# Score tiles of the softmax statistics pass visited in an interleaved short and long order, with a separate sequence number for buffers and semaphores

A Trainium2 kernel in raw Bass, reviewed for correctness before it was run.

## The reference

~~~python
import numpy as np
import jax
import jax.numpy as jnp
def _softmax(x, axis=-1):
    return jax.nn.softmax(x, axis=axis)
def _gelu(x):
    return jax.nn.gelu(x, approximate=True)
def _silu(x):
    return jax.nn.silu(x)
def _sigmoid(x):
    return jax.nn.sigmoid(x)
def _layernorm(x, axis=-1, eps=1e-05):
    m = jnp.mean(x, axis=axis, keepdims=True)
    v = jnp.var(x, axis=axis, keepdims=True)
    return (x - m) / jnp.sqrt(v + eps)
def _scatter_add(tgt, idx, src, axis=0):
    return tgt.at[idx].add(src)
def _segment_sum(src, seg, n):
    return jax.ops.segment_sum(src, seg, n)
kernel_name = 'mk_macaron_d1_jaxref_r4_ecf8da'
def setup_inputs(seed: int=0):
    np.random.seed(seed)
    _w = jnp.asarray
    def _L0_attn_setup():
        import jax, jax.numpy as jnp
        import numpy as np
        B, T, C = (1, 1024, 512)
        H = 16
        D = C // H
        BLOCK = 64
        WINDOW = 256
        DILATION = 64
        GLOBAL_TOKENS = 128
        ROPE_BASE = 10000.0
        SCALE = 1.0 / np.sqrt(D)
        def _rope(x):
            t = jnp.arange(x.shape[2], dtype=jnp.float32)
            inv_freq = 1.0 / ROPE_BASE ** (jnp.arange(0, D, 2, dtype=jnp.float32) / D)
            freqs = jnp.outer(t, inv_freq)
            emb = jnp.concatenate([freqs, freqs], axis=-1)
            cos = jnp.cos(emb)[None, None].astype(x.dtype)
            sin = jnp.sin(emb)[None, None].astype(x.dtype)
            x1, x2 = jnp.split(x, 2, axis=-1)
            rot = jnp.concatenate([-x2, x1], axis=-1)
            return x * cos + rot * sin
        def _token_mask(seq_len):
            nb = (seq_len + BLOCK - 1) // BLOCK
            bp = jnp.arange(nb)
            qb, kb = (bp[:, None], bp[None, :])
            dist = qb - kb
            window_blocks = WINDOW // BLOCK
            window_mask = (dist >= 0) & (dist <= window_blocks)
            global_blocks = max(1, GLOBAL_TOKENS // BLOCK)
            global_mask = kb < global_blocks
            dilation_blocks = max(1, DILATION // BLOCK)
            dilated_mask = kb % dilation_blocks == 0
            causal_mask = kb <= qb
            block_mask = (window_mask | global_mask | dilated_mask) & causal_mask
            tok = jnp.repeat(jnp.repeat(block_mask, BLOCK, axis=0), BLOCK, axis=1)
            return tok[:seq_len, :seq_len]
        key = jax.random.key(seed)
        ks = jax.random.split(key, 5)
        x = jax.random.normal(ks[0], (B, T, C), dtype=jnp.float32)
        w_q = jax.random.normal(ks[1], (C, C), dtype=jnp.float32) * 0.02
        w_k = jax.random.normal(ks[2], (C, C), dtype=jnp.float32) * 0.02
        w_v = jax.random.normal(ks[3], (C, C), dtype=jnp.float32) * 0.02
        w_o = jax.random.normal(ks[4], (C, C), dtype=jnp.float32) * 0.02
        return {'x': x, 'w_q': w_q, 'w_k': w_k, 'w_v': w_v, 'w_o': w_o}
    _L0_attn_in = _L0_attn_setup()
    def _L0_ffn_setup():
        import jax, jax.numpy as jnp
        import numpy as np
        LN_EPS = 1e-05
        Q_EPS = 1e-05
        def ternary_quantize(w):
            scale = jnp.mean(jnp.abs(w))
            return jnp.clip(jnp.round(w / (scale + Q_EPS)), -1.0, 1.0)
        def layernorm(x, gamma, beta):
            mu = jnp.mean(x, axis=-1, keepdims=True)
            var = jnp.mean(jnp.square(x - mu), axis=-1, keepdims=True)
            return (x - mu) * jax.lax.rsqrt(var + LN_EPS) * gamma + beta
        key = jax.random.key(seed)
        k_x, k_w = jax.random.split(key)
        B, S, D_IN, D_OUT = (4, 512, 512, 512)
        x = jax.random.normal(k_x, (B, S, D_IN), dtype=jnp.float32)
        std = np.sqrt(2.0 / D_OUT).astype(np.float32)
        weight = jax.random.normal(k_w, (D_OUT, D_IN), dtype=jnp.float32) * std
        bias = jnp.zeros((D_OUT,), dtype=jnp.float32)
        ln_gamma = jnp.ones((D_IN,), dtype=jnp.float32)
        ln_beta = jnp.zeros((D_IN,), dtype=jnp.float32)
        return {'x': x, 'weight': weight, 'bias': bias, 'ln_gamma': ln_gamma, 'ln_beta': ln_beta}
    _L0_ffn_in = _L0_ffn_setup()
    _d = {'L0_attn_x': _L0_attn_in['x'], 'L0_attn_w_q': _L0_attn_in['w_q'], 'L0_attn_w_k': _L0_attn_in['w_k'], 'L0_attn_w_v': _L0_attn_in['w_v'], 'L0_attn_w_o': _L0_attn_in['w_o'], 'L0_ffn_weight': _L0_ffn_in['weight'], 'L0_ffn_bias': _L0_ffn_in['bias'], 'L0_ffn_ln_gamma': _L0_ffn_in['ln_gamma'], 'L0_ffn_ln_beta': _L0_ffn_in['ln_beta']}
    _x0 = _d['L0_attn_x']
    _d['L0_attn_x'] = jax.random.normal(jax.random.fold_in(jax.random.key(seed), 1), (2, 1024, 512), dtype=_x0.dtype)
    del _x0
    return _d
def reference(L0_attn_x, L0_attn_w_q, L0_attn_w_k, L0_attn_w_v, L0_attn_w_o, L0_ffn_weight, L0_ffn_bias, L0_ffn_ln_gamma, L0_ffn_ln_beta):
    def _L0_attn_ref(x, w_q, w_k, w_v, w_o):
        import jax, jax.numpy as jnp
        import numpy as np
        B, T, C = (1, 1024, 512)
        H = 16
        D = C // H
        BLOCK = 64
        WINDOW = 256
        DILATION = 64
        GLOBAL_TOKENS = 128
        ROPE_BASE = 10000.0
        SCALE = 1.0 / np.sqrt(D)
        def _rope(x):
            t = jnp.arange(x.shape[2], dtype=jnp.float32)
            inv_freq = 1.0 / ROPE_BASE ** (jnp.arange(0, D, 2, dtype=jnp.float32) / D)
            freqs = jnp.outer(t, inv_freq)
            emb = jnp.concatenate([freqs, freqs], axis=-1)
            cos = jnp.cos(emb)[None, None].astype(x.dtype)
            sin = jnp.sin(emb)[None, None].astype(x.dtype)
            x1, x2 = jnp.split(x, 2, axis=-1)
            rot = jnp.concatenate([-x2, x1], axis=-1)
            return x * cos + rot * sin
        def _token_mask(seq_len):
            nb = (seq_len + BLOCK - 1) // BLOCK
            bp = jnp.arange(nb)
            qb, kb = (bp[:, None], bp[None, :])
            dist = qb - kb
            window_blocks = WINDOW // BLOCK
            window_mask = (dist >= 0) & (dist <= window_blocks)
            global_blocks = max(1, GLOBAL_TOKENS // BLOCK)
            global_mask = kb < global_blocks
            dilation_blocks = max(1, DILATION // BLOCK)
            dilated_mask = kb % dilation_blocks == 0
            causal_mask = kb <= qb
            block_mask = (window_mask | global_mask | dilated_mask) & causal_mask
            tok = jnp.repeat(jnp.repeat(block_mask, BLOCK, axis=0), BLOCK, axis=1)
            return tok[:seq_len, :seq_len]
        Bc, Tc, Cc = x.shape
        q = (x @ w_q.T).reshape(Bc, Tc, H, D).transpose(0, 2, 1, 3)
        k = (x @ w_k.T).reshape(Bc, Tc, H, D).transpose(0, 2, 1, 3)
        v = (x @ w_v.T).reshape(Bc, Tc, H, D).transpose(0, 2, 1, 3)
        q = _rope(q)
        k = _rope(k)
        scores = jnp.einsum('bhqd,bhkd->bhqk', q, k) * SCALE
        tok_mask = _token_mask(Tc)
        scores = jnp.where(tok_mask[None, None], scores, -jnp.inf)
        attn = jax.nn.softmax(scores, axis=-1)
        ctx = jnp.einsum('bhqk,bhkd->bhqd', attn, v)
        ctx = ctx.transpose(0, 2, 1, 3).reshape(Bc, Tc, Cc)
        return ctx @ w_o.T
    def _L0_ffn_ref(x, weight, bias, ln_gamma, ln_beta):
        import jax, jax.numpy as jnp
        import numpy as np
        LN_EPS = 1e-05
        Q_EPS = 1e-05
        def ternary_quantize(w):
            scale = jnp.mean(jnp.abs(w))
            return jnp.clip(jnp.round(w / (scale + Q_EPS)), -1.0, 1.0)
        def layernorm(x, gamma, beta):
            mu = jnp.mean(x, axis=-1, keepdims=True)
            var = jnp.mean(jnp.square(x - mu), axis=-1, keepdims=True)
            return (x - mu) * jax.lax.rsqrt(var + LN_EPS) * gamma + beta
        xn = layernorm(x, ln_gamma, ln_beta)
        w_q = ternary_quantize(weight)
        return jnp.einsum('bsi,oi->bso', xn, w_q) + bias
    x = L0_attn_x
    x = x + 0.5 * _L0_ffn_ref(_layernorm(x, axis=-1), L0_ffn_weight, L0_ffn_bias, L0_ffn_ln_gamma, L0_ffn_ln_beta)
    x = x + _L0_attn_ref(_layernorm(x, axis=-1), L0_attn_w_q, L0_attn_w_k, L0_attn_w_v, L0_attn_w_o)
    x = x + 0.5 * _L0_ffn_ref(_layernorm(x, axis=-1), L0_ffn_weight, L0_ffn_bias, L0_ffn_ln_gamma, L0_ffn_ln_beta)
    return x
_drawn_inputs = setup_inputs
def setup_inputs(seed=0):
    import zlib
    import numpy as np
    out = dict(_drawn_inputs(seed))
    spreads = {'L0_ffn_bias': (0.0, 0.8), 'L0_ffn_ln_gamma': (1.0, 0.2), 'L0_ffn_ln_beta': (0.0, 0.1)}
    factors = {'L0_attn_w_q': 8.0, 'L0_attn_w_k': 8.0, 'L0_attn_w_v': 8.0, 'L0_attn_w_o': 8.0}
    for name, (base, spread) in spreads.items():
        noise = np.random.default_rng([zlib.crc32(name.encode()), seed]).standard_normal(out[name].shape)
        drawn = base * np.exp(spread * noise) if base else spread * noise
        out[name] = jnp.asarray(drawn.astype(out[name].dtype))
    for name, factor in factors.items():
        out[name] = (out[name] * factor).astype(out[name].dtype)
    return out
~~~

## The kernel before

This version passed the check below.

~~~python
from contextlib import ExitStack
import concourse.bass as bass
from concourse import mybir
F32 = mybir.dt.float32
F16 = mybir.dt.float16
ALU = mybir.AluOpType
ACT = mybir.ActivationFunctionType
AX = mybir.AxisListType
BATCH, T, C, HEADS = 2, 1024, 512, 16
D = C // HEADS
P = 128
TILES = T // P
CC = C // P
HALF = 512
BLOCKS = T // HALF
GH = P // D
GROUPS = HEADS // GH
SETS = 3
LN_EPS = 1e-5
Q_EPS = 1e-5
W_SCALE = 64.0
QK_SCALE = 16.0
CTX_SCALE = 16.0
EXP_SCALE = float(D) ** -0.5 / (QK_SCALE * QK_SCALE)
LSE_ROW = 2048.0
MASK_ROW = 3 * D
LSE_FIRST = MASK_ROW + TILES
ROWS_A = LSE_FIRST
ROWS_B = LSE_FIRST + 3
STEPS = 48
A_TILES = GH * TILES
B_ORDER = [(half, j) for half in range(BLOCKS) for j in range(4 * half + 4)]
PROJ_AT = [10 * m for m in range(4)]
LSE_TR_AT = [18, 28, 38, 44]
LAST_STEP = STEPS * (GROUPS + 2) + 8
DVE_LINKS = 3 * TILES + 5 * HEADS
def macaron(nc, x, w_q, w_k, w_v, w_o, w_f, bias, gamma, beta, cos_t, sin_t, ident_in, ident16_in,
            q_rows, k_rows, spread, out):
    ctx = ExitStack()
    with ctx:
        def sb(name, shape, dt):
            return ctx.enter_context(nc.sbuf_tensor(name, shape, dt))
        def sem(name):
            return ctx.enter_context(nc.semaphore(name))
        xs = sb("xs", [P, TILES, C], F32)
        xh = sb("xh", [P, CC, T], F16)
        xl = sb("xl", [P, CC, T], F16)
        vs = sb("vs", [P, TILES, C], F32)
        ch = sb("ch", [P, GROUPS, T], F16)
        cl = sb("cl", [P, GROUPS, T], F16)
        wh = sb("wh", [P, 4, CC, C], F16)
        wl = sb("wl", [P, 4, CC, C], F16)
        wt = sb("wt", [P, CC, C], F16)
        cos_s = sb("cos_s", [P, T], F32)
        sin_s = sb("sin_s", [P, T], F32)
        qst = sb("qst", [P, SETS, GH, T], F16)
        kst = sb("kst", [P, SETS, GH, T], F16)
        rhl = sb("rhl", [P, 2, 2, HALF], F16)
        t1 = sb("t1", [P, 2, HALF], F32)
        fh = sb("fh", [P, CC, HALF], F16)
        fl = sb("fl", [P, CC, HALF], F16)
        big = sb("big", [P, 24 * 256], F32)
        y = big[:, 0:4096].rearrange("p (b t c) -> p b t c", b=2, t=4)
        f = big[:, 4096:6144].rearrange("p (c n) -> p c n", c=CC)
        probs = big[:, 0:4096].rearrange("p (s h n) -> p s h n", s=2, h=GH)
        rot = big[:, 4096:5120].rearrange("p (s n) -> p s n", s=2)
        stage = [vs[:, 0:4, :], vs[:, 4:8, :],
                 ch[:, :, :].rearrange("p g t -> p (g t)").bitcast(F32).rearrange("p (a b) -> p a b", a=4),
                 cl[:, :, :].rearrange("p g t -> p (g t)").bitcast(F32).rearrange("p (a b) -> p a b", a=4)]
        wf_s = xs[:, 0:4, :]
        wtg = xl[:, 0:2, :].rearrange("p a t -> p (a t)").rearrange("p (a b) -> p a b", a=4)
        biasb = sb("biasb", [P, C], F32)
        ident = sb("ident", [P, P], F32)
        ident16 = sb("ident16", [P, P], F16)
        ones = sb("ones", [P, P], F32)
        gam = sb("gam", [P, CC], F32)
        bet = sb("bet", [P, CC], F32)
        sums = sb("sums", [P, 4], F32)
        stats = sb("stats", [P, TILES, 6], F32)
        mv = sb("mv", [P, TILES, 2], F32)
        var_e = sb("var_e", [P, TILES], F32)
        half_neg = sb("half_neg", [P, TILES], F32)
        rstd = sb("rstd", [P, TILES], F32)
        rmax = sb("rmax", [P, GROUPS * A_TILES], F32)
        nmax = sb("nmax", [P, GROUPS * A_TILES], F32)
        rsum = sb("rsum", [P, GROUPS * A_TILES], F32)
        lsum = sb("lsum", [P, GROUPS * A_TILES], F32)
        lrow = sb("lrow", [P, 2, TILES], F32)
        lres = sb("lres", [P, 2, TILES], F32)
        lparts = sb("lparts", [P, 2, 3, TILES], F16)
        lrows = sb("lrows", [3 * TILES, 2, P], F16)
        hold = sb("hold", [P, 6], F32)
        ps = [ctx.enter_context(nc.psum_tensor(f"ps{i}", [P, HALF], F32)) for i in range(4, 8)]
        pa = [ctx.enter_context(nc.psum_tensor(f"pa{i}", [P, T], F32)) for i in range(2)]
        tr = [pa[0][:, 0:HALF], pa[0][:, HALF:T], pa[1][:, 0:HALF], pa[1][:, HALF:T]]
        pb = ps[0:2]
        acc = ps[2]
        pp = ps[3]
        s_const = sem("s_const")
        s_w = [sem(f"s_w{i}") for i in range(5)]
        s_rows = sem("s_rows")
        s_pool0 = sem("s_pool0")
        s_abs = sem("s_abs")
        s_tot = sem("s_tot")
        s_tern = sem("s_tern")
        s_wh = sem("s_wh")
        s_wl = sem("s_wl")
        s_x = [sem(f"s_x{i}") for i in range(BLOCKS)]
        s_link = sem("s_link")
        s_aggr = sem("s_aggr")
        s_var = sem("s_var")
        s_rstd = sem("s_rstd")
        s_y = sem("s_y")
        s_xb = sem("s_xb")
        s_ytr = sem("s_ytr")
        s_f = sem("s_f")
        s_fh = sem("s_fh")
        s_fl = sem("s_fl")
        s_ffn = sem("s_ffn")
        s_xup = sem("s_xup")
        s_xtr = sem("s_xtr")
        s_xh = sem("s_xh")
        s_xl = sem("s_xl")
        s_v = sem("s_v")
        s_vs = sem("s_vs")
        s_proj = sem("s_proj")
        s_rot = sem("s_rot")
        s_spread = [sem(f"s_spread{i}") for i in range(2)]
        s_rope = sem("s_rope")
        s_rh = sem("s_rh")
        s_rl = sem("s_rl")
        s_stack = [sem(f"s_stack{i}") for i in range(4)]
        s_qa = sem("s_qa")
        s_rmax = sem("s_rmax")
        s_max = sem("s_max")
        s_ea = sem("s_ea")
        s_ln = sem("s_ln")
        s_lp = sem("s_lp")
        s_ltr = sem("s_ltr")
        s_lrows = sem("s_lrows")
        s_lse = [sem(f"s_lse{i}") for i in range(GH)]
        s_qb = sem("s_qb")
        s_eb = sem("s_eb")
        s_pv = sem("s_pv")
        s_ch = sem("s_ch")
        s_cl = sem("s_cl")
        s_o = sem("s_o")
        s_oup = sem("s_oup")
        s_out = sem("s_out")
        STORED = 16 * TILES
        block = ctx.enter_context(nc.Block())
        def proj_unit(k, lag=0):
            g, r = divmod(k - lag, STEPS)
            for m in range(4):
                if 0 <= g < GROUPS and PROJ_AT[m] <= r < PROJ_AT[m] + 6:
                    return g, m, r - PROJ_AT[m]
        def proj_after(k, lag):
            u = proj_unit(k, lag)
            return u[:2] if u and u[2] == 5 else None
        def a_tile(k, lag=0):
            g, r = divmod(k - lag, STEPS)
            if 1 <= g <= GROUPS and r < 40 and r % 5 < 4:
                n = r - r // 5
                return g - 1, n // TILES, n % TILES
        def lse_head(k, at):
            g, r = divmod(k - at, STEPS)
            if 1 <= g <= GROUPS and r % 10 == 0 and r < 40:
                return g - 1, r // 10
        def lse_transposed(k, lag=0):
            g, r = divmod(k - lag, STEPS)
            if 1 <= g <= GROUPS and r in LSE_TR_AT:
                return g - 1, LSE_TR_AT.index(r)
        def b_unit(k):
            g, r = divmod(k, STEPS)
            if 2 <= g < GROUPS + 2:
                half, j = B_ORDER[r // GH]
                q0 = max(half * HALF, j * P)
                return g - 2, r // GH, r % GH, half, j, q0, (half + 1) * HALF - q0
        def pv_step(k):
            g, r = divmod(k - 6, STEPS)
            if 2 <= g < GROUPS + 2 and r % GH == 0:
                half, j = B_ORDER[r // GH]
                q0 = max(half * HALF, j * P)
                return g - 2, r // GH, half, j, q0, (half + 1) * HALF - q0
        def ctx_half(k):
            s = pv_step(k - 1)
            return (s[0], s[2]) if s and s[3] == 4 * s[2] + 3 else None
        @block.sync
        def _(sp):
            sp.dma_start(wf_s, w_f.rearrange("(a p) o -> p a o", p=P)).then_inc(s_w[4], 16)
            sp.dma_start(ident[:, :], ident_in).then_inc(s_const, 16)
            sp.dma_start(ident16[:, :], ident16_in).then_inc(s_const, 16)
            for i, w in enumerate((w_q, w_k, w_v, w_o)):
                sp.dma_start(stage[i], w.rearrange("(a p) o -> p a o", p=P)).then_inc(s_w[i], 16)
            sp.dma_start(gam[:, :], gamma).then_inc(s_const, 16)
            sp.dma_start(bet[:, :], beta).then_inc(s_const, 16)
            sp.dma_start(biasb[:, :], bias.broadcast_to([P, C])).then_inc(s_const, 16)
            sp.dma_start(cos_s[:, :], cos_t).then_inc(s_const, 16)
            sp.dma_start(sin_s[:, :], sin_t).then_inc(s_const, 16)
            for stack, first, last, rows in ((qst, MASK_ROW, LSE_FIRST, q_rows), (kst, MASK_ROW, ROWS_B, k_rows)):
                sp.dma_start(stack[first:last, :, :, :].rearrange("r s h t -> r (s h) t"),
                             rows.rearrange("r (a t) -> r a t", a=1).broadcast_to([last - first, SETS * GH, T])
                             ).then_inc(s_rows, 16)
            sp.wait_ge(s_tern, 1)
            sp.sem_inc(s_out, 16)
            with sp.Fori(0, BATCH) as b:
                sp.wait_ge(s_out, b * STORED + 16)
                for bl in range(BLOCKS):
                    sp.dma_start(xs[:, 4 * bl:4 * bl + 4, :],
                                 x[bass.ds(b, 1), bl * HALF:(bl + 1) * HALF, :].rearrange("b (t p) c -> p (b t) c", p=P)
                                 ).then_inc(s_x[bl], 16)
                for k in range(LAST_STEP):
                    if u := proj_after(k, 6):
                        g, m = u
                        n = 4 * g + m
                        sp.wait_ge(s_rl, b * 16 + n + 1)
                        if n >= 2:
                            g2, m2 = divmod(n - 2, 4)
                            sp.wait_ge(s_stack[m2], (b * GROUPS + g2 + 1) * 16)
                        low, again = (slice(0, 3, 2), 1) if m % 2 else (slice(0, 2), 2)
                        sp.dma_start(spread[n % 2, low].rearrange("a p t -> p a t"), rhl[:, n % 2, :, :]
                                     ).then_inc(s_spread[n % 2], 16)
                        sp.dma_start(spread[n % 2, again], rhl[:, n % 2, 0, :]).then_inc(s_spread[n % 2], 16)
                    if u := proj_after(k, 9):
                        g, m = u
                        n = 4 * g + m
                        dst, cols = (kst if m % 2 else qst), slice(m // 2 * HALF, (m // 2 + 1) * HALF)
                        sp.wait_ge(s_spread[n % 2], (b * 8 + n // 2 + 1) * 32)
                        if g >= SETS:
                            sp.wait_ge(s_qb, b * STEPS * GROUPS + STEPS * (g - SETS + 1))
                        sp.dma_start(dst[0:MASK_ROW, g % SETS, :, cols],
                                     spread[n % 2].rearrange("a (d h) t -> (a d) h t", h=GH)).then_inc(s_stack[m], 16)
                    if e := lse_transposed(k, 2):
                        g, h = e
                        n = GH * g + h
                        sp.wait_ge(s_lrows, b * 16 + n + 1)
                        sp.dma_start(qst[LSE_FIRST:ROWS_B, g % SETS, h, :], lrows[:, n % 2, :]).then_inc(s_lse[h], 16)
                for r in range(TILES):
                    sp.wait_ge(s_xup, b * 16 + TILES + r + 1)
                    sp.dma_start(out[bass.ds(b, 1), r * P:(r + 1) * P, :].rearrange("b p c -> p (b c)"), xs[:, r, :]).then_inc(s_out, 16)
            sp.wait_ge(s_out, BATCH * STORED + 16)
        @block.gpsimd
        def _(pool):
            pool.memset(ones[:, :], 1.0).then_inc(s_pool0, 1)
            pool.memset(half_neg[:, :], -0.5).then_inc(s_pool0, 1)
            pool.wait_ge(s_pool0, 2)
            pool.wait_ge(s_const, 16 * 7)
            pool.tensor_scalar(biasb[:, :], biasb[:, :], 0.5, None, ALU.mult).then_inc(s_pool0, 1)
            pool.wait_ge(s_pool0, 3)
            links = 0
            with pool.Fori(0, BATCH) as b:
                def rstd_of(bl, i):
                    cols = slice(4 * bl, 4 * bl + 4)
                    pool.wait_ge(s_var, b * 6 + i + 1)
                    pool.tensor_tensor(rstd[:, cols], var_e[:, cols], half_neg[:, cols], ALU.pow).then_inc(s_rstd, 1)
                def add_bias(bl, n):
                    pool.wait_ge(s_y, b * 24 + n)
                    for r in range(4 * bl, 4 * bl + 4):
                        pool.tensor_tensor(xs[:, r, :], xs[:, r, :], biasb[:, :], ALU.add).then_inc(s_xb, 1)
                def low_part(bl, n):
                    for cc in range(CC):
                        pool.wait_ge(s_fh, b * 16 + n + cc + 1)
                        pool.tensor_tensor(fl[:, cc, :], f[:, cc, :], fh[:, cc, :], ALU.subtract).then_inc(s_fl, 1)
                def ffn(i, n_y, n_f):
                    rstd_of(0, i)
                    rstd_of(1, i + 1)
                    add_bias(0, n_y + 4)
                    low_part(0, n_f)
                    add_bias(1, n_y + 8)
                    low_part(1, n_f + 4)
                ffn(0, 0, 0)
                rstd_of(0, 2)
                rstd_of(1, 3)
                for k in range(LAST_STEP):
                    if u := proj_after(k, 2):
                        n = 4 * u[0] + u[1]
                        pool.wait_ge(s_rot, b * 16 + n + 1)
                        pool.tensor_tensor(t1[:, n % 2, :], t1[:, n % 2, :], rot[:, n % 2, :], ALU.add).then_inc(s_rope, 1)
                    if u := proj_after(k, 5):
                        n = 4 * u[0] + u[1]
                        pool.wait_ge(s_rh, b * 16 + n + 1)
                        pool.tensor_tensor(rhl[:, n % 2, 1, :], t1[:, n % 2, :], rhl[:, n % 2, 0, :], ALU.subtract
                                           ).then_inc(s_rl, 1)
                ffn(4, 16, 8)
                pool.wait_ge(s_out, b * STORED + STORED + 16)
        @block.scalar
        def _(act):
            nc.scalar.preload_act_table_set("natural_log_exp_and_others")
            for i in range(4):
                act.wait_ge(s_w[i], 16)
                nc.scalar.activation(wh[:, i, :, :], stage[i], ACT.Copy, scale=W_SCALE).then_inc(s_wh, 1)
            with act.Fori(0, BATCH) as b:
                def scale_shift(n_t):
                    for cc in range(CC):
                        act.wait_ge(s_ytr, b * 16 + n_t + cc + 1)
                        if n_t + cc >= CC:
                            act.wait_ge(s_fl, b * 16 + n_t + cc + 1 - CC)
                        nc.scalar.activation(f[:, cc, :], tr[cc], ACT.Identity, bias=bet[:, cc:cc + 1],
                                             scale=gam[:, cc:cc + 1]).then_inc(s_f, 1)
                def x_high(bl):
                    for cc in range(CC):
                        act.wait_ge(s_xtr, b * 8 + CC * bl + cc + 1)
                        nc.scalar.activation(xh[:, cc, bl * HALF:(bl + 1) * HALF], tr[cc], ACT.Copy).then_inc(s_xh, 1)
                act.wait_ge(s_const, 16 * 7)
                scale_shift(0)
                scale_shift(CC)
                x_high(0)
                x_high(1)
                for r in range(TILES):
                    act.wait_ge(s_v, b * TILES + r + 1)
                    nc.scalar.activation(vs[:, r, :], ps[2 + r % 2][:, :], ACT.Copy, scale=1.0 / W_SCALE).then_inc(s_vs, 1)
                for k in range(LAST_STEP):
                    if t := b_unit(k):
                        g, st, h, half, j, q0, n = t
                        u = STEPS * g + GH * st + h
                        act.wait_ge(s_qb, b * 192 + u + 1)
                        if 12 * g + st >= 2:
                            act.wait_ge(s_pv, b * 48 + 12 * g + st - 1)
                        nc.scalar.activation(probs[:, st % 2, h, 0:n], pb[u % 2][:, 0:n], ACT.Exp,
                                             scale=EXP_SCALE).then_inc(s_eb, 1)
                    if t := a_tile(k, 1):
                        g, h, i = t
                        a = A_TILES * g + TILES * h + i
                        act.wait_ge(s_max, b * 128 + a + 1)
                        nc.scalar.activation(pa[a % 2][:, 0:(i + 1) * P], pa[a % 2][:, 0:(i + 1) * P], ACT.Exp,
                                             bias=nmax[:, a:a + 1], scale=EXP_SCALE,
                                             accum_out=rsum[:, a:a + 1]).then_inc(s_ea, 1)
                    if e := lse_head(k, 11):
                        n = GH * e[0] + e[1]
                        act.wait_ge(s_ea, b * 128 + TILES * (n + 1))
                        nc.scalar.activation(lsum[:, TILES * n:TILES * (n + 1)], rsum[:, TILES * n:TILES * (n + 1)],
                                             ACT.Ln).then_inc(s_ln, 1)
                    if u := proj_after(k, 4):
                        n = 4 * u[0] + u[1]
                        act.wait_ge(s_rope, b * 16 + n + 1)
                        if n >= 2:
                            act.wait_ge(s_spread[n % 2], (b * 8 + n // 2) * 32)
                        nc.scalar.activation(rhl[:, n % 2, 0, :], t1[:, n % 2, :], ACT.Copy).then_inc(s_rh, 1)
                    if c := ctx_half(k):
                        g, half = c
                        act.wait_ge(s_pv, b * 48 + 12 * g + 4 + 8 * half)
                        nc.scalar.activation(ch[:, g, half * HALF:(half + 1) * HALF], acc[:, :], ACT.Copy,
                                             scale=CTX_SCALE).then_inc(s_ch, 1)
                scale_shift(2 * CC)
                scale_shift(3 * CC)
                act.wait_ge(s_out, b * STORED + STORED + 16)
        @block.vector
        def _(dve):
            dve.wait_ge(s_w[4], 16)
            nc.vector.tensor_reduce(sums[:, 0:1], wf_s, AX.XY, ALU.add, apply_absolute_value=True).then_inc(s_abs, 1)
            dve.wait_ge(s_tot, 1)
            nc.vector.tensor_scalar(sums[:, 1:2], ps[3][:, 0:1], 1.0 / (C * C), Q_EPS, ALU.mult, ALU.add).then_inc(s_abs, 1)
            dve.wait_ge(s_abs, 2)
            nc.vector.tensor_scalar(sums[:, 2:3], sums[:, 1:2], 0.5, None, ALU.mult).then_inc(s_abs, 1)
            nc.vector.tensor_scalar(sums[:, 3:4], sums[:, 1:2], -0.5, None, ALU.mult).then_inc(s_abs, 1)
            dve.wait_ge(s_abs, 4)
            nc.vector.tensor_scalar(wtg, wf_s, sums[:, 2:3], None, ALU.is_gt).then_inc(s_abs, 1)
            dve.wait_ge(s_abs, 5)
            nc.vector.scalar_tensor_tensor(wt[:, :, :], wf_s, sums[:, 3:4], wtg, ALU.is_lt, ALU.subtract).then_inc(s_tern, 1)
            for i in range(4):
                dve.wait_ge(s_wh, i + 1)
                nc.vector.scalar_tensor_tensor(wl[:, i, :, :], stage[i], W_SCALE, wh[:, i, :, :],
                                               ALU.mult, ALU.subtract).then_inc(s_wl, 1)
            with dve.Fori(0, BATCH) as b:
                links = [0]
                def link(ins):
                    links[0] += 1
                    ins.then_inc(s_link, 1)
                    dve.wait_ge(s_link, b * DVE_LINKS + links[0])
                def statistics(bl, n, mul, add):
                    for r in range(4 * bl, 4 * bl + 4):
                        last = nc.vector.bn_stats(stats[:, r, :], xs[:, r, :])
                        last = last.then_inc(s_link, 1)
                        links[0] += 1
                    dve.wait_ge(s_link, b * DVE_LINKS + links[0])
                    nc.vector.memset(hold[:, n - 1:n], 0.0)
                    for r in range(4 * bl, 4 * bl + 4):
                        nc.vector.bn_aggr(mv[:, r, :], stats[:, r, :]).then_inc(s_aggr, 1)
                    dve.wait_ge(s_aggr, b * 24 + 4 * n)
                    cols = slice(4 * bl, 4 * bl + 4)
                    nc.vector.tensor_scalar(var_e[:, cols], mv[:, cols, 1], mul, add, ALU.mult, ALU.add).then_inc(s_var, 1)
                def normalize(bl, n, n_tr):
                    dve.wait_ge(s_rstd, b * 6 + n)
                    if n_tr:
                        dve.wait_ge(*n_tr)
                    for r in range(4 * bl, 4 * bl + 4):
                        nc.vector.tensor_scalar(y[:, bl, r % 4, :], xs[:, r, :], mv[:, r, 0:1], rstd[:, r:r + 1],
                                                ALU.subtract, ALU.mult).then_inc(s_y, 1)
                def f_high(n):
                    for cc in range(CC):
                        dve.wait_ge(s_f, b * 16 + n + cc + 1)
                        if n + cc >= CC:
                            dve.wait_ge(s_ffn, b * 16 + n)
                        nc.vector.tensor_copy(fh[:, cc, :], f[:, cc, :]).then_inc(s_fh, 1)
                def ffn_update(bl, n):
                    for i, r in enumerate(range(4 * bl, 4 * bl + 4)):
                        dve.wait_ge(s_ffn, b * 16 + n + i + 1)
                        dve.wait_ge(s_xb, b * 16 + n + i + 1)
                        nc.vector.scalar_tensor_tensor(xs[:, r, :], ps[r % 2][:, :], -0.5, xs[:, r, :],
                                                       ALU.mult, ALU.add).then_inc(s_xup, 1)
                def ffn(n_r, n_f, y_free):
                    statistics(0, n_r + 1, 1 + LN_EPS, LN_EPS * LN_EPS)
                    statistics(1, n_r + 2, 1 + LN_EPS, LN_EPS * LN_EPS)
                    normalize(0, n_r + 1, y_free)
                    normalize(1, n_r + 2, None)
                    f_high(n_f)
                    ffn_update(0, n_f)
                    f_high(n_f + 4)
                    ffn_update(1, n_f + 4)
                dve.wait_ge(s_x[0], b * 16 + 16)
                dve.wait_ge(s_x[1], b * 16 + 16)
                ffn(0, 0, None)
                for bl in range(BLOCKS):
                    dve.wait_ge(s_xup, b * 16 + 4 * bl + 4)
                    statistics(bl, 3 + bl, 1.0, LN_EPS)
                    normalize(bl, 3 + bl, (s_ytr, b * 16 + 4 * bl + 4))
                for bl in range(BLOCKS):
                    for cc in range(CC):
                        n = CC * bl + cc
                        dve.wait_ge(s_xh, b * 8 + n + 1)
                        cols = slice(bl * HALF, (bl + 1) * HALF)
                        nc.vector.tensor_tensor(xl[:, cc, cols], tr[cc], xh[:, cc, cols], ALU.subtract).then_inc(s_xl, 1)
                for k in range(LAST_STEP):
                    if t := a_tile(k):
                        g, h, i = t
                        a = A_TILES * g + TILES * h + i
                        dve.wait_ge(s_qa, b * 128 + a + 1)
                        nc.vector.tensor_reduce(rmax[:, a:a + 1], pa[a % 2][:, 0:(i + 1) * P], AX.X, ALU.max,
                                                negate=True).then_inc(s_rmax, 1)
                        dve.wait_ge(s_rmax, b * 128 + a + 1)
                        nc.vector.tensor_scalar(nmax[:, a:a + 1], rmax[:, a:a + 1], EXP_SCALE, None,
                                                ALU.mult).then_inc(s_max, 1)
                    if u := proj_after(k, 1):
                        n = 4 * u[0] + u[1]
                        cols = slice(u[1] // 2 * HALF, (u[1] // 2 + 1) * HALF)
                        dve.wait_ge(s_proj, b * 16 + n + 1)
                        if n >= 2:
                            dve.wait_ge(s_rl, b * 16 + n - 1)
                        nc.vector.tensor_tensor(t1[:, n % 2, :], pp[:, :], cos_s[:, cols], ALU.mult)
                        H2 = P // 2
                        nc.vector.tensor_tensor(rot[0:H2, n % 2, :], pp[H2:P, :], sin_s[H2:P, cols], ALU.mult)
                        nc.vector.tensor_tensor(rot[H2:P, n % 2, :], pp[0:H2, :], sin_s[0:H2, cols], ALU.mult
                                                ).then_inc(s_rot, 1)
                    if e := lse_head(k, 12):
                        n = GH * e[0] + e[1]
                        s = n % 2
                        cols = slice(TILES * n, TILES * (n + 1))
                        dve.wait_ge(s_ln, b * 16 + n + 1)
                        if n >= 2:
                            dve.wait_ge(s_ltr, b * 16 + n - 1)
                        link(nc.vector.tensor_tensor(lrow[:, s, :], nmax[:, cols], lsum[:, cols], ALU.subtract))
                        link(nc.vector.tensor_scalar(lrow[:, s, :], lrow[:, s, :], 1.0 / (EXP_SCALE * LSE_ROW), None, ALU.mult))
                        link(nc.vector.tensor_copy(lparts[:, s, 0, :], lrow[:, s, :]))
                        link(nc.vector.tensor_tensor(lres[:, s, :], lrow[:, s, :], lparts[:, s, 0, :], ALU.subtract))
                        link(nc.vector.tensor_copy(lparts[:, s, 1, :], lres[:, s, :]))
                        nc.vector.tensor_tensor(lparts[:, s, 2, :], lres[:, s, :], lparts[:, s, 1, :],
                                                ALU.subtract).then_inc(s_lp, 1)
                    if e := lse_transposed(k, 1):
                        n = GH * e[0] + e[1]
                        dve.wait_ge(s_ltr, b * 16 + n + 1)
                        if n >= 2:
                            g2, h2 = divmod(n - 2, GH)
                            dve.wait_ge(s_lse[h2], (b * GROUPS + g2 + 1) * 16)
                        nc.vector.tensor_copy(lrows[:, n % 2, :], pp[0:3 * TILES, 0:P // 2].bitcast(F16)).then_inc(s_lrows, 1)
                    if c := ctx_half(k):
                        g, half = c
                        cols = slice(half * HALF, (half + 1) * HALF)
                        dve.wait_ge(s_ch, b * 8 + 2 * g + half + 1)
                        nc.vector.scalar_tensor_tensor(cl[:, g, cols], acc[:, :], CTX_SCALE, ch[:, g, cols],
                                                       ALU.mult, ALU.subtract).then_inc(s_cl, 1)
                for r in range(TILES):
                    dve.wait_ge(s_o, b * TILES + r + 1)
                    nc.vector.scalar_tensor_tensor(xs[:, r, :], ps[2 + r % 2][:, :], 1.0 / (CTX_SCALE * W_SCALE),
                                                   xs[:, r, :], ALU.mult, ALU.add).then_inc(s_oup, 1)
                dve.wait_ge(s_oup, b * TILES + TILES)
                ffn(4, 8, None)
                assert links[0] == DVE_LINKS, links
                dve.wait_ge(s_out, b * STORED + STORED + 16)
        @block.tensor
        def _(pe):
            pe.wait_ge(s_pool0, 1)
            pe.wait_ge(s_abs, 1)
            nc.tensor.matmul(ps[3][:, 0:1], ones[:, :], sums[:, 0:1], start=True, stop=True).then_inc(s_tot, 1)
            pe.wait_ge(s_const, 16 * 7)
            pe.wait_ge(s_tern, 1)
            pe.wait_ge(s_wl, 4)
            pe.wait_ge(s_rows, 32)
            with pe.Fori(0, BATCH) as b:
                def y_chunks(bl, s_done):
                    for cc in range(CC):
                        for r in range(4):
                            last = nc.tensor.transpose(tr[cc][:, r * P:(r + 1) * P], y[:, bl, r, cc * P:(cc + 1) * P],
                                                       ident[:, :])
                        last.then_inc(s_done, 1)
                def ffn_products(bl, n):
                    pe.wait_ge(s_fh, b * 16 + n + CC)
                    pe.wait_ge(s_fl, b * 16 + n + CC)
                    for i in range(4):
                        if n + i >= 2:
                            pe.wait_ge(s_xup, b * 16 + n + i - 1)
                        for a, part in enumerate((fh, fl)):
                            for cc in range(CC):
                                last = nc.tensor.matmul(ps[i % 2][:, :], part[:, cc, i * P:(i + 1) * P], wt[:, cc, :],
                                                        start=(a == 0 and cc == 0), stop=(a == 1 and cc == CC - 1))
                        last.then_inc(s_ffn, 1)
                def ffn(n_y, n_f):
                    pe.wait_ge(s_y, b * 24 + n_y + 4)
                    y_chunks(0, s_ytr)
                    pe.wait_ge(s_y, b * 24 + n_y + 8)
                    pe.wait_ge(s_f, b * 16 + n_f + 4)
                    y_chunks(1, s_ytr)
                    ffn_products(0, n_f)
                    ffn_products(1, n_f + 4)
                ffn(0, 0)
                for bl in range(BLOCKS):
                    pe.wait_ge(s_y, b * 24 + 12 + 4 * bl)
                    if bl:
                        pe.wait_ge(s_xl, b * 8 + 4)
                    else:
                        pe.wait_ge(s_f, b * 16 + 8)
                    y_chunks(bl, s_xtr)
                def products(dst, lhs, rhs, order):
                    for n, (a, c) in enumerate(order):
                        last = nc.tensor.matmul(dst, lhs(a, c), rhs(a, c), start=(n == 0), stop=(n == len(order) - 1))
                    return last
                PASSES = [(0, 0), (1, 0), (0, 1)]
                xp, cp, wp = (xh, xl), (ch, cl), (wh, wl)
                for r in range(TILES):
                    pe.wait_ge(s_xl, b * 8 + 4 * (r // 4) + 4)
                    if r >= 2:
                        pe.wait_ge(s_vs, b * TILES + r - 1)
                    n = 0
                    for pa_, pb_ in PASSES:
                        for cc in range(CC):
                            last = nc.tensor.matmul(ps[2 + r % 2][:, :], xp[pa_][:, cc, r * P:(r + 1) * P],
                                                    wp[pb_][:, 2, cc, :], start=(n == 0), stop=(n == 3 * CC - 1))
                            n += 1
                    last.then_inc(s_v, 1)
                pe.wait_ge(s_vs, b * TILES + TILES)
                evacuated = 0
                transposed = 0
                for k in range(LAST_STEP):
                    if t := b_unit(k):
                        g, st, h, half, j, q0, n = t
                        u = STEPS * g + GH * st + h
                        if st == 0 or st == 4:
                            pe.wait_ge(s_lse[h], (b * GROUPS + g + 1) * 16)
                        if u >= 2:
                            pe.wait_ge(s_eb, b * 192 + u - 1)
                        nc.tensor.matmul(pb[u % 2][:, 0:n], kst[0:ROWS_B, g % SETS, h, j * P:(j + 1) * P],
                                         qst[0:ROWS_B, g % SETS, h, q0:q0 + n], start=True, stop=True).then_inc(s_qb, 1)
                    if t := a_tile(k):
                        g, h, i = t
                        a = A_TILES * g + TILES * h + i
                        if h == 0:
                            for m in range(2 + 2 * (i // 4)):
                                pe.wait_ge(s_stack[m], (b * GROUPS + g + 1) * 16)
                        if a >= 2:
                            pe.wait_ge(s_ea, b * 128 + a - 1)
                        for c0 in range(0, (i + 1) * P, HALF):
                            n = min(HALF, (i + 1) * P - c0)
                            last = nc.tensor.matmul(pa[a % 2][:, c0:c0 + n], qst[0:ROWS_A, g % SETS, h, i * P:(i + 1) * P],
                                                    kst[0:ROWS_A, g % SETS, h, c0:c0 + n], start=True, stop=True)
                        last.then_inc(s_qa, 1)
                    if u := proj_unit(k):
                        g, m, i = u
                        if i == 0:
                            if evacuated:
                                pe.wait_ge(s_rot, b * 16 + evacuated)
                            if transposed:
                                pe.wait_ge(s_lrows, b * 16 + transposed)
                        for n in (2 * i, 2 * i + 1):
                            a, cc = divmod(n, CC)
                            xw, ww = ((0, 0), (1, 0), (0, 1))[a]
                            last = nc.tensor.matmul(pp[:, :], wp[ww][:, m % 2, cc, g * P:(g + 1) * P],
                                                    xp[xw][:, cc, m // 2 * HALF:(m // 2 + 1) * HALF],
                                                    start=(n == 0), stop=(n == 3 * CC - 1))
                        if i == 5:
                            last.then_inc(s_proj, 1)
                            evacuated += 1
                    if e := lse_transposed(k):
                        n = GH * e[0] + e[1]
                        if evacuated:
                            pe.wait_ge(s_rot, b * 16 + evacuated)
                        pe.wait_ge(s_lp, b * 16 + n + 1)
                        if transposed:
                            pe.wait_ge(s_lrows, b * 16 + transposed)
                        nc.tensor.transpose(pp[0:3 * TILES, 0:P // 2].bitcast(F16),
                                            lparts[:, n % 2, :, :].rearrange("p a t -> p (a t)"),
                                            ident16[:, :]).then_inc(s_ltr, 1)
                        transposed += 1
                    if t := pv_step(k):
                        g, st, half, j, q0, n = t
                        pe.wait_ge(s_eb, b * 192 + STEPS * g + GH * (st + 1))
                        if j == 0 and (g or half):
                            pe.wait_ge(s_cl, b * 8 + 2 * g + half)
                        for h in range(GH):
                            last = nc.tensor.matmul(acc[h * D:(h + 1) * D, q0 - half * HALF:HALF],
                                                    vs[:, j, (GH * g + h) * D:(GH * g + h + 1) * D],
                                                    probs[:, st % 2, h, 0:n], start=(j == 0), stop=(j == 4 * half + 3),
                                                    skip_group_check=True)
                        last.then_inc(s_pv, 1)
                pe.wait_ge(s_lrows, b * 16 + 16)
                pe.wait_ge(s_cl, b * 8 + 8)
                for r in range(TILES):
                    if r >= 2:
                        pe.wait_ge(s_oup, b * TILES + r - 1)
                    n = 0
                    for pa_, pb_ in PASSES:
                        for g in range(GROUPS):
                            last = nc.tensor.matmul(ps[2 + r % 2][:, :], cp[pa_][:, g, r * P:(r + 1) * P],
                                                    wp[pb_][:, 3, g, :], start=(n == 0), stop=(n == 3 * GROUPS - 1))
                            n += 1
                    last.then_inc(s_o, 1)
                ffn(16, 8)
                pe.wait_ge(s_out, b * STORED + STORED + 16)
_INS = ["L0_attn_x", "L0_attn_w_q", "L0_attn_w_k", "L0_attn_w_v", "L0_attn_w_o", "L0_ffn_weight",
        "L0_ffn_bias", "L0_ffn_ln_gamma", "L0_ffn_ln_beta"]
def _constants():
    import numpy as np
    inv = (np.float32(1.0) / np.power(np.float32(10000.0), np.arange(0, D, 2, dtype=np.float32) / np.float32(D))).astype(np.float32)
    freqs = np.outer(np.arange(T, dtype=np.float32), inv).astype(np.float32)
    unit = QK_SCALE / W_SCALE
    pair = np.arange(P) % (P // 2) // GH
    cos = (np.cos(freqs).astype(np.float32)[:, pair].T * np.float32(unit)).astype(np.float32)
    sign = np.where(np.arange(P) < P // 2, 1.0, -1.0).astype(np.float32)[:, None]
    sin = (np.sin(freqs).astype(np.float32)[:, pair].T * sign * np.float32(unit)).astype(np.float32)
    tok = np.arange(T)
    own = np.arange(TILES)[:, None] == tok[None, :] // P
    late = (tok % P >= 64)[None, :]
    q_rows = np.where(own & ~late, 32768.0, 0.0).astype(np.float16)
    k_rows = np.concatenate([np.where(own & late, -32768.0, 0.0), np.full((3, T), LSE_ROW)]).astype(np.float16)
    return {"cos_t": np.ascontiguousarray(cos), "sin_t": np.ascontiguousarray(sin),
            "ident": np.eye(P, dtype=np.float32), "ident16": np.eye(P, dtype=np.float16),
            "q_rows": q_rows, "k_rows": k_rows}
def _by_halves(w):
    return w.reshape(GROUPS, GH, 2, D // 2, C).transpose(0, 2, 3, 1, 4).reshape(C, C)
def kernel(**inputs):
    import numpy as _np
    import concourse.bacc as _bacc
    from concourse import mybir as _mybir
    from concourse.bass_utils import run_bass_kernel_spmd as _run
    nc = _bacc.Bacc("TRN2", target_bir_lowering=False, num_devices=1)
    arrays, args = {}, []
    named = [(n, _np.asarray(inputs[n])) for n in _INS]
    named = [(n, _by_halves(a) if n[-3:] in ("w_q", "w_k") else a) for n, a in named]
    named = [(n, _np.ascontiguousarray(a.T if "_w" in n else a.reshape(CC, P).T if "_ln_" in n else a.reshape(1, C)
                                       if "_bias" in n else a)) for n, a in named] + list(_constants().items())
    for name, a in named:
        arrays[f"in_{name}_dram"] = a
        args.append(nc.dram_tensor(f"in_{name}_dram", a.shape, _mybir.dt.from_np(a.dtype), kind="ExternalInput").ap())
    out = nc.dram_tensor("out_0_dram", (BATCH, T, C), F32, kind="ExternalOutput").ap()
    spread = nc.dram_tensor("spread", (2, 3, P, HALF), F16, kind="Internal").ap()
    macaron(nc, *args, spread, out)
    r = _run(nc, [arrays], core_ids=[0])
    return r.results[0]["out_0_dram"]
~~~

## The change

The first attention pass computes, per head, the row maximum and the sum of exponentials for eight causal query tiles whose widths grow from 128 to 1024 keys. The change visits them in the order 0, 4, 1, 5, 2, 6, 3, 7, so that wide and narrow tiles alternate and the load on the tensor, vector and scalar engines is more even from step to step. `a_tile` now also returns a running number `s`. It selects the PSUM buffer and the semaphore counts, while `a`, built from the tile's own index, still selects the statistics column.

~~~diff
--- before.py
+++ after.py
@@ -27,8 +27,9 @@
 LSE_FIRST = MASK_ROW + TILES
 ROWS_A = LSE_FIRST
 ROWS_B = LSE_FIRST + 3
 STEPS = 48
+A_ORDER = [0, 4, 1, 5, 2, 6, 3, 7]
 A_TILES = GH * TILES
 B_ORDER = [(half, j) for half in range(BLOCKS) for j in range(4 * half + 4)]
 PROJ_AT = [10 * m for m in range(4)]
 LSE_TR_AT = [18, 28, 38, 44]
@@ -160,9 +161,9 @@
         def a_tile(k, lag=0):
             g, r = divmod(k - lag, STEPS)
             if 1 <= g <= GROUPS and r < 40 and r % 5 < 4:
                 n = r - r // 5
-                return g - 1, n // TILES, n % TILES
+                return g - 1, n // TILES, A_ORDER[n % TILES], A_TILES * (g - 1) + n
         def lse_head(k, at):
             g, r = divmod(k - at, STEPS)
             if 1 <= g <= GROUPS and r % 10 == 0 and r < 40:
                 return g - 1, r // 10
@@ -318,12 +319,12 @@
                             act.wait_ge(s_pv, b * 48 + 12 * g + st - 1)
                         nc.scalar.activation(probs[:, st % 2, h, 0:n], pb[u % 2][:, 0:n], ACT.Exp,
                                              scale=EXP_SCALE).then_inc(s_eb, 1)
                     if t := a_tile(k, 1):
-                        g, h, i = t
+                        g, h, i, s = t
                         a = A_TILES * g + TILES * h + i
-                        act.wait_ge(s_max, b * 128 + a + 1)
-                        nc.scalar.activation(pa[a % 2][:, 0:(i + 1) * P], pa[a % 2][:, 0:(i + 1) * P], ACT.Exp,
+                        act.wait_ge(s_max, b * 128 + s + 1)
+                        nc.scalar.activation(pa[s % 2][:, 0:(i + 1) * P], pa[s % 2][:, 0:(i + 1) * P], ACT.Exp,
                                              bias=nmax[:, a:a + 1], scale=EXP_SCALE,
                                              accum_out=rsum[:, a:a + 1]).then_inc(s_ea, 1)
                     if e := lse_head(k, 11):
                         n = GH * e[0] + e[1]
@@ -421,14 +422,14 @@
                         cols = slice(bl * HALF, (bl + 1) * HALF)
                         nc.vector.tensor_tensor(xl[:, cc, cols], tr[cc], xh[:, cc, cols], ALU.subtract).then_inc(s_xl, 1)
                 for k in range(LAST_STEP):
                     if t := a_tile(k):
-                        g, h, i = t
+                        g, h, i, s = t
                         a = A_TILES * g + TILES * h + i
-                        dve.wait_ge(s_qa, b * 128 + a + 1)
-                        nc.vector.tensor_reduce(rmax[:, a:a + 1], pa[a % 2][:, 0:(i + 1) * P], AX.X, ALU.max,
+                        dve.wait_ge(s_qa, b * 128 + s + 1)
+                        nc.vector.tensor_reduce(rmax[:, a:a + 1], pa[s % 2][:, 0:(i + 1) * P], AX.X, ALU.max,
                                                 negate=True).then_inc(s_rmax, 1)
-                        dve.wait_ge(s_rmax, b * 128 + a + 1)
+                        dve.wait_ge(s_rmax, b * 128 + s + 1)
                         nc.vector.tensor_scalar(nmax[:, a:a + 1], rmax[:, a:a + 1], EXP_SCALE, None,
                                                 ALU.mult).then_inc(s_max, 1)
                     if u := proj_after(k, 1):
                         n = 4 * u[0] + u[1]
@@ -549,18 +550,18 @@
                             pe.wait_ge(s_eb, b * 192 + u - 1)
                         nc.tensor.matmul(pb[u % 2][:, 0:n], kst[0:ROWS_B, g % SETS, h, j * P:(j + 1) * P],
                                          qst[0:ROWS_B, g % SETS, h, q0:q0 + n], start=True, stop=True).then_inc(s_qb, 1)
                     if t := a_tile(k):
-                        g, h, i = t
+                        g, h, i, s = t
                         a = A_TILES * g + TILES * h + i
                         if h == 0:
                             for m in range(2 + 2 * (i // 4)):
                                 pe.wait_ge(s_stack[m], (b * GROUPS + g + 1) * 16)
-                        if a >= 2:
-                            pe.wait_ge(s_ea, b * 128 + a - 1)
+                        if s >= 2:
+                            pe.wait_ge(s_ea, b * 128 + s - 1)
                         for c0 in range(0, (i + 1) * P, HALF):
                             n = min(HALF, (i + 1) * P - c0)
-                            last = nc.tensor.matmul(pa[a % 2][:, c0:c0 + n], qst[0:ROWS_A, g % SETS, h, i * P:(i + 1) * P],
+                            last = nc.tensor.matmul(pa[s % 2][:, c0:c0 + n], qst[0:ROWS_A, g % SETS, h, i * P:(i + 1) * P],
                                                     kst[0:ROWS_A, g % SETS, h, c0:c0 + n], start=True, stop=True)
                         last.then_inc(s_qa, 1)
                     if u := proj_unit(k):
                         g, m, i = u
~~~

## The check

The check is the build for the chip, then a run in the instruction-level simulator with its race detector on. The run must end, and the outputs must be finite and agree with the reference within bounds. The ways it can end:

A. it passes
B. a data race: two accesses to the same memory (SBUF, PSUM or DRAM) that nothing orders, a PSUM bank conflict among them
C. a semaphore race: a wait that different increments can meet, or an increment or clear that is not ordered with a wait and can change what the wait sees
D. deadlock or hang: instructions wait on each other for ever, whether the build finds the cycle, the simulator stops, or the run times out
E. NaN or inf turns up in an output or on the way
F. wrong values: finite, but they differ from the reference by more than the check allows
G. a read of memory that was never written or still holds another tile's data, or an access out of bounds
H. the build refuses the kernel: no space, an operand or instruction that the hardware rules do not allow, or a check of the builder such as low-precision accumulation
I. the chip stops the program with an error

## The review, before the run

**Two indices.** `a_tile` returns `A_ORDER[n % TILES]` and `A_TILES * (g - 1) + n`, with n running 0 to 31 per group. So `s` is 0 to 127 per batch in issue order, exactly the value the old `a` had. `A_ORDER` is a permutation of 0..7, so `a = A_TILES * g + TILES * h + i` covers each head's eight columns once. All three callers (scalar, vector, tensor) unpack four values. The vector body reuses `s = n % 2` in the `lse_head` branch, but every `a_tile` branch unpacks `s` afresh.

**Semaphore counts.**
- `s_qa`, `s_rmax`, `s_max` and `s_ea` each rise once per tile, 128 per batch, each from one engine in issue order.
- Every per-tile wait on them now uses `s`: `s_qa`, `s_rmax` and `s_max` at `s + 1`, `s_ea` at `s - 1`. Leaving one wait on `a` would have broken this: the second tile has s = 1 but a = 4. None is left.

**PSUM `pa`.**
- The tensor engine writes `pa[s % 2]`, the vector engine reduces it, and the scalar engine exponentiates it in place.
- The matmul waits `s_ea` for `b * 128 + s - 1`, which means tile s-2, the last user of that buffer, is finished. The reduction of s-2 precedes its exponential through `s_max`.
- Tiles 0–3 now always use `pa[0]` and tiles 4–7 `pa[1]`. Each matmul still stays within 512 columns, and the reader covers only the `(i + 1) * P` columns just written. The live tiles s and s-1 sit in different banks.
- Tiles s = 0 and 1 have no `s_ea` wait. The earlier `tr` readers of the same banks are closed by `pe.wait_ge(s_xl, ...)` in the V loop, and batch 1 by the `s_out` wait at the end of each trip.
- The closing FFN's transposes into `pa` follow `pe.wait_ge(s_lrows, b * 16 + 16)`, which implies every exponential.

**Statistics columns.**
- `nmax[:, a]` and `rsum[:, a]` are written out of column order. `lse_head` at lag 11 waits `s_ea` for `TILES * (n + 1)`, all eight tiles of the head whatever their order.
- The vector engine's read of `nmax` follows `s_ln`, which follows those exponentials and hence `s_max`.
- Columns remain in token order, so `lparts`, the transpose and the row DMA into `qst` place the values at the right queries.

**Operand arrival, the place that deserves the least trust.**
- For h = 0 the wait is `range(2 + 2 * (i // 4))`. Tile 0 needs the first halves of q and k, stacks 0 and 1. Tile 4 needs stacks 1, 2 and 3, and waits for all four. Later tiles and heads are behind it in program order.
- Tile 4 moves from r = 5 to r = 1, so the tensor engine blocks on `s_stack[3]` at relative step 49 instead of 53.
- The last projection ends at step 35. Rotation is at 36, the add at 37, the high part at 39, the low part at 40, the spread DMA at 41 and the stack DMA at 44.
- No wait ahead of that DMA needs a tensor instruction at step 49 or later. Its `s_qb` wait for `g >= SETS` asks for group g-3, finished in the previous period. The sync queue's row DMA at step 40 needs only the transpose of step 38. The earlier block costs time but makes no cycle.

**Reuse of `qst`/`kst`.** A stack DMA for group g waits for the B units of g-3, which follow that group's A tiles on the tensor engine. The A tiles read rows below `LSE_FIRST`, disjoint from the row DMAs.

**Shapes and numerics.** Each tile has the same operands, mask rows, maximum and accumulator as before; only the order differs. No allocation or dtype changes, so the build sees the same kinds of instruction.

Chances: A 95%, B 1.5%, C 0.5%, D 1%, E 0.3%, F 1%, G 0.4%, H 0.2%, I 0.1%.
Forecast: A

## The result

The version passed the check.

## An earlier try

An earlier version of this change deadlocked:

~~~text
DeadlockException: Deadlock detected!
simulate(): machine quiescent with 25 timeline(s) still parked — deadlock:
  core 0 I-139: parked on SemWait { wait: SyncWait { sync_type: semaphore, id: 138, ant_name: Some("s_rl"), wait_mode: sem_ge_reg, wait_value: None, wait_reg: Some("SP_tmp_136") }, receive_overhead_ns: 0 }
  core 0 I-2638: parked on SemWait { wait: SyncWait { sync_type: semaphore, id: 143, ant_name: Some("s_qa"), wait_mode: sem_ge_reg, wait_value: None, wait_reg: Some("DVE_tmp_2635") }, receive_overhead_ns: 7 }
  core 0 I-2640: parked on DeviceAcquire { device: Engine { engine: DVE, component: WAIT_STAGE }, role: OTHER, parts: DeviceParts { mask: 65535, mode: 0 } }
  core 0 I-2642: parked on DeviceAcquire { device: Engine { engine: DVE, component: WAIT_STAGE }, role: OTHER, parts: DeviceParts { mask: 65535, mode: 0 } }
  core 0 I-4417: parked on DeviceAcquire { device: Engine { engine: PE, component: WAIT_STAGE }, role: OTHER, parts: DeviceParts { mask: 65535, mode: 0 } }
  core 0 I-4417: parked on SemWait { wait: SyncWait { sync_type: semaphore, id: 146, ant_name: Some("s_ea"), wait_mode: sem_ge_reg, wait_value: None, wait_reg: Some("PE_tmp_4414") }, receive_overhead_ns: 29 }
[cut]
~~~

From that version to this one:

~~~diff
--- before.py
+++ after.py
@@ -28,6 +28,7 @@
 ROWS_A = LSE_FIRST
 ROWS_B = LSE_FIRST + 3
 STEPS = 48
+A_ORDER = [0, 4, 1, 5, 2, 6, 3, 7]
 A_TILES = GH * TILES
 B_ORDER = [(half, j) for half in range(BLOCKS) for j in range(4 * half + 4)]
 PROJ_AT = [10 * m for m in range(4)]
@@ -161,7 +162,7 @@
             g, r = divmod(k - lag, STEPS)
             if 1 <= g <= GROUPS and r < 40 and r % 5 < 4:
                 n = r - r // 5
-                return g - 1, n // TILES, (n % 2) * 4 + n % TILES // 2
+                return g - 1, n // TILES, A_ORDER[n % TILES], A_TILES * (g - 1) + n
         def lse_head(k, at):
             g, r = divmod(k - at, STEPS)
             if 1 <= g <= GROUPS and r % 10 == 0 and r < 40:
@@ -319,10 +320,10 @@
                         nc.scalar.activation(probs[:, st % 2, h, 0:n], pb[u % 2][:, 0:n], ACT.Exp,
                                              scale=EXP_SCALE).then_inc(s_eb, 1)
                     if t := a_tile(k, 1):
-                        g, h, i = t
+                        g, h, i, s = t
                         a = A_TILES * g + TILES * h + i
-                        act.wait_ge(s_max, b * 128 + a + 1)
-                        nc.scalar.activation(pa[a % 2][:, 0:(i + 1) * P], pa[a % 2][:, 0:(i + 1) * P], ACT.Exp,
+                        act.wait_ge(s_max, b * 128 + s + 1)
+                        nc.scalar.activation(pa[s % 2][:, 0:(i + 1) * P], pa[s % 2][:, 0:(i + 1) * P], ACT.Exp,
                                              bias=nmax[:, a:a + 1], scale=EXP_SCALE,
                                              accum_out=rsum[:, a:a + 1]).then_inc(s_ea, 1)
                     if e := lse_head(k, 11):
@@ -422,12 +423,12 @@
                         nc.vector.tensor_tensor(xl[:, cc, cols], tr[cc], xh[:, cc, cols], ALU.subtract).then_inc(s_xl, 1)
                 for k in range(LAST_STEP):
                     if t := a_tile(k):
-                        g, h, i = t
+                        g, h, i, s = t
                         a = A_TILES * g + TILES * h + i
-                        dve.wait_ge(s_qa, b * 128 + a + 1)
-                        nc.vector.tensor_reduce(rmax[:, a:a + 1], pa[a % 2][:, 0:(i + 1) * P], AX.X, ALU.max,
+                        dve.wait_ge(s_qa, b * 128 + s + 1)
+                        nc.vector.tensor_reduce(rmax[:, a:a + 1], pa[s % 2][:, 0:(i + 1) * P], AX.X, ALU.max,
                                                 negate=True).then_inc(s_rmax, 1)
-                        dve.wait_ge(s_rmax, b * 128 + a + 1)
+                        dve.wait_ge(s_rmax, b * 128 + s + 1)
                         nc.vector.tensor_scalar(nmax[:, a:a + 1], rmax[:, a:a + 1], EXP_SCALE, None,
                                                 ALU.mult).then_inc(s_max, 1)
                     if u := proj_after(k, 1):
@@ -550,16 +551,16 @@
                         nc.tensor.matmul(pb[u % 2][:, 0:n], kst[0:ROWS_B, g % SETS, h, j * P:(j + 1) * P],
                                          qst[0:ROWS_B, g % SETS, h, q0:q0 + n], start=True, stop=True).then_inc(s_qb, 1)
                     if t := a_tile(k):
-                        g, h, i = t
+                        g, h, i, s = t
                         a = A_TILES * g + TILES * h + i
                         if h == 0:
                             for m in range(2 + 2 * (i // 4)):
                                 pe.wait_ge(s_stack[m], (b * GROUPS + g + 1) * 16)
-                        if a >= 2:
-                            pe.wait_ge(s_ea, b * 128 + a - 1)
+                        if s >= 2:
+                            pe.wait_ge(s_ea, b * 128 + s - 1)
                         for c0 in range(0, (i + 1) * P, HALF):
                             n = min(HALF, (i + 1) * P - c0)
-                            last = nc.tensor.matmul(pa[a % 2][:, c0:c0 + n], qst[0:ROWS_A, g % SETS, h, i * P:(i + 1) * P],
+                            last = nc.tensor.matmul(pa[s % 2][:, c0:c0 + n], qst[0:ROWS_A, g % SETS, h, i * P:(i + 1) * P],
                                                     kst[0:ROWS_A, g % SETS, h, c0:c0 + n], start=True, stop=True)
                         last.then_inc(s_qa, 1)
                     if u := proj_unit(k):
~~~

## Which parts matter

Each of these was run through the same check:

- the change without its part at lines 322 to 325 (from `g, h, i = t`) of the kernel before: was refused by the build ("ValueError: too many values to unpack (expected 3) /   line 655, in kernel: macaron(nc, *args, spread, out) /   line 287, in macaron: @block.scalar")
- the change without its part at lines 425 to 430 (from `g, h, i = t`) of the kernel before: was refused by the build ("ValueError: too many values to unpack (expected 3) /   line 655, in kernel: macaron(nc, *args, spread, out) /   line 348, in macaron: @block.vector")
- the change without its part at lines 558 to 562 (from `if a >= 2:`) of the kernel before: deadlocked ("DeadlockException: Deadlock detected! / simulate(): machine quiescent with 25 timeline(s) still parked — deadlock: /   core 0 I-139: parked on SemWait { wait: SyncWait { sync_type: semaphore, id: 138, ant_name: Some("s_rl"), wait_mode: sem_ge_reg, wait_value: None, wait_reg: Some("SP_tmp_136") }, receive_overhead_ns: 0 }")

## Why

**One number had done three jobs.** In the kernel before, `a` chose the `pa` buffer, counted semaphores and named the statistics column. That worked while tiles were issued in column order. With `A_ORDER` the jobs part: column numbers in the first head run 0, 4, 1, 5, 2, 6, 3, 7, while issue numbers run 0, 1, 2 and so on. The passing version takes buffers and counts from `s`, and columns from `a`.

**Counts against waits.** `s_qa`, `s_rmax`, `s_max` and `s_ea` each rise by one per tile, in issue order. The per-tile waits ask for `s + 1` on the first three and `s - 1` on `s_ea`.

The earlier try shows the slip. It permuted the tiles but kept `a` in the waits. In code order on the tensor engine, the first tile (a = 0) takes no `s_ea` wait. The second tile (a = 4, first trip) reaches `pe.wait_ge(s_ea, b * 128 + a - 1)`, which is 3. Only one tile has been multiplied by then, so `s_ea` can reach only 1. Its third increment needs the third tile's matmul, which stands behind this wait in the same queue. The tensor engine therefore waits for its own later work.

The vector engine's second tile waits for `s_qa` at 5, and one increment was made. The dump names both: I-4417 on `s_ea` and I-2638 on `s_qa`. The wait values are in registers and not printed, so 3 and 5 come from counting.

The first dump line, on `s_rl`, is downstream. The stalled tile precedes `proj_unit` in the step, so group 1's first projection cannot finish, nor the low part that sync waits for.

The run without lines 558 to 562 decides that the tensor engine's part is enough alone: it deadlocked with scalar and vector on `s`. Those lines also hold `pa[a % 2]`, but the count of 3 stops the engine before the wrong buffer matters.

**Buffers.** `pa[s % 2]` alternates, and the wait for `s - 1` increments proves that tile s-2, the last user, is finished. Had all three engines kept `pa[a % 2]` with the new counts, tiles 0 and 4 would both use `pa[0]` back to back. The matmul of tile 4 could then write while tile 0 was being reduced or exponentiated (not run).

**Statistics.** `nmax[:, a:a + 1]` and `rsum[:, a:a + 1]` stay in query order. `act.wait_ge(s_ea, b * 128 + TILES * (n + 1))` covers all eight tiles of a head in any order. Storing by `s` would give six of each head's eight query tiles another tile's row value later; tiles 0 and 7 keep their columns (not run).

**Operands.** `for m in range(2 + 2 * (i // 4))` follows the tile index, so tile 4, now second, waits for all four stacks. A test by position would ask for two, leaving tile 4's queries unordered with their DMA (not run). The fourth stack DMA stands at step 44 of the group's period and tile 4 at step 49, so the earlier wait closes no cycle. The passing run confirms that.

**Not settled.** The runs without lines 322 to 325 and 425 to 430 failed on unpacking four values into three. They show nothing about the scalar or vector waits. By count, leaving `a` in either engine's waits would also stall at the second tile (not run). Whether the new order is faster is not shown.

## On a chip

No chip run is shown, so the pass leaves timing on a chip open, including any gain from alternating wide and narrow tiles. The Trainium skill's page on PSUM says that two engines on one bank and quadrant at once raise an error; by the code, `s_qa`, `s_max` and `s_ea` keep the three engines apart on each `pa` buffer from tile to tile of this pass.

## The review in hindsight

The forecast of A was right. The deciding step was to separate issue order from column order and then check every per-tile wait: "Every per-tile wait on them now uses `s`". The review also said that leaving one wait on `a` would break the counts, since "the second tile has s = 1 but a = 4". The earlier try and the run without lines 558 to 562 deadlocked just as that count predicts.

The second useful step placed tile 4's earlier stack wait (step 49) against the fourth stack DMA (step 44) and looked for a cycle through the sync queue. The passing run bears that out.

One statement goes beyond the evidence: "The earlier block costs time" was not measured. Step numbers are places in program order, and no run shown reports a duration.

## What to carry to other kernels

When a change permutes the order of work, list every use of the old index and sort them: semaphore counts and buffer rotation follow issue order, while storage columns and operand-arrival tests follow the item's own index. Put the first item whose two numbers differ into each wait and count how many increments can exist by then; for the tensor engine's `s_ea` wait here, that gives 3 wanted against 1 possible. In a deadlock dump, do not take the first parked line as the cause: look for a wait whose missing increment depends on work behind it in the same queue.
